# A change to a kernel

A Trainium2 kernel in raw Bass. Each change is traced through the code before it is run; then its result is given, and at the end why.

## The inputs

From the reference program:

~~~python
kernel_name = 'mk_xattn_ffn_d1_seqx_r4_3b9cda'
~~~

The reference program's inputs, by name, type and shape:

~~~text
x: float32 [8, 256, 512]
ctx_2048: float32 [8, 256, 512]
mask_Bx1x2048_fk1: float32 [8, 1, 512]
L0_xattn_Wq: float32 [256, 256]
L0_xattn_bq: float32 [256]
L0_xattn_Wk: float32 [256, 256]
L0_xattn_bk: float32 [256]
L0_xattn_Wv: float32 [256, 256]
L0_xattn_bv: float32 [256]
L0_ffn_router_w: float32 [8, 512]
L0_ffn_shared_gate: float32 [352, 512]
L0_ffn_shared_up: float32 [352, 512]
L0_ffn_shared_down: float32 [512, 352]
L0_ffn_w_gate: float32 [8, 352, 512]
L0_ffn_w_up: float32 [8, 352, 512]
L0_ffn_w_down: float32 [8, 512, 352]
~~~

## The kernel

This version passes the check below. Parts that the changes do not touch are left out, as marked.

~~~python
import concourse.bass as bass
from concourse import mybir
from contextlib import ExitStack
F32 = mybir.dt.float32
BF = mybir.dt.bfloat16
U32 = mybir.dt.uint32
I32 = mybir.dt.int32
ALU = mybir.AluOpType
ACT = mybir.ActivationFunctionType
AX = mybir.AxisListType
B = 8
T = 512
# ... lines 13 to 15 left out
NTILE = 23
# ... lines 17 to 23 left out
IW = (128, 128, 96)
# ... lines 25 to 27 left out
    def at(self, when, emit):
        self.items.append((when, len(self.items), emit))
# ... lines 30 to 32 left out
class Chain:
    def __init__(self, sem):
        self.sem, self.n = sem, 0
    def step(self, eng, ins):
        ins.then_inc(self.sem, 1)
        self.n += 1
        eng.wait_ge(self.sem, self.n)
def xattn_moe(nc, x, ctx, mask, maskc, wqkv, bqk, bv, sg, su, sd, we, out):
    prt = nc.dram_tensor("scr_parts", (NU, 2, 128, 3, T), BF, kind="Internal").ap()
    auxq = nc.dram_tensor("scr_auxq", (B, 9, T), BF, kind="Internal").ap()
    auxk = nc.dram_tensor("scr_auxk", (B, 12, T), BF, kind="Internal").ap()
    sums = nc.dram_tensor("scr_sums", (NU, 8, T), F32, kind="Internal").ap()
    recs = nc.dram_tensor("scr_recs", (NU, 128, 32), F32, kind="Internal").ap()
    xs = nc.dram_tensor("scr_xs", (256 * NTILE, T), BF, kind="Internal").ap()
    ys = nc.dram_tensor("scr_ys", (256 * NTILE, T), BF, kind="Internal").ap()
    stack = ExitStack()
    with stack:
        def sb(name, shape, dt):
            return stack.enter_context(nc.sbuf_tensor(name, shape, dt))
        def sem(name):
            return stack.enter_context(nc.semaphore(name))
        X = sb("X", [128, 16, T], F32)
        ident = sb("ident", [128, 128], F32)
        identb = sb("identb", [128, 128], BF)
# ... lines 57 to 60 left out
        YB0 = sb("YB0", [128, 8, T], BF)
        BIG = sb("BIG", [128, 8, 4352], BF)
        big = BIG[:, :, :].rearrange("p e n -> p (e n)")
        QK = big[:, 0:24576].rearrange("p (a b c d) -> p a b c d", a=3, b=2, c=8)
        late = big[:, 24576:34816].bitcast(F32)
        VT = late[:, 0:4096].rearrange("p (a b c d) -> p a b c d", a=2, b=4, c=16)
        FB = late[:, 4096:5120].rearrange("p (a t) -> p a t", a=2)
        E = sb("E", [128, 4, 4, T], F32)
        CT = sb("CT", [128, 2, 2, T], F32)
        XN = sb("XN", [128, 2, 2, T], F32)
        WP = sb("WP", [128, 3072], F32)
        WQ = WP[:, 0:1536].rearrange("p (a b c) -> p a b c", a=3, b=2)
        PT = WP[:, 1536:3072].bitcast(BF).rearrange("p (a b c) -> p a b c", a=2, b=3)
# ... lines 74 to 84 left out
        NMP = sb("NMP", [128, 2, 4, 12], BF)
        NT = sb("NT", [12, T], BF)
# ... lines 87 to 89 left out
        MV = sb("MV", [128, 4, 2], F32)
# ... lines 91 to 95 left out
        iotai = sb("iotai", [128, NTILE], I32)
        iotaf = sb("iotaf", [128, NTILE], F32)
# ... lines 98 to 100 left out
        ET = sb("ET", [128, NTILE], I32)
        PS = stack.enter_context(nc.psum_tensor("PS", [128, 8, T], F32))
        AVB, MIS = 6, 7
        misb = PS[0:12, MIS, :].bitcast(BF)
        qkf = QK[:, :, :, :, :].rearrange("p a b c d -> p (a b c d)")
        ef = E[:, :, :, :].rearrange("p a b c -> p (a b c)")
        MK = ef[:, 1536:1568]
        Z = ef[:, 1568:1664].rearrange("p (k t) -> p k t", k=3)
        ZP = ef[:, 1664:1808].bitcast(BF).rearrange("p (r k t) -> p r k t", r=3, k=3)
        yT = [E[:, b, :, :] for b in range(4)]
        TH = WP[:, 2048:3072].rearrange("p (a n) -> p a n", a=2)
        Y = [CT[:, :, :, :].rearrange("p a b n -> p (a b) n"), XN[:, :, :, :].rearrange("p a b n -> p (a b) n")]
        YBF = [YB0[:, 0:4, :], YB0[:, 4:8, :]] + [ML[:, 0, 2 * i:2 * i + 2, :].rearrange("p a t -> p (a t)").bitcast(BF)
                                                  .rearrange("p (a t) -> p a t", a=4) for i in range(2)]
        HS = WP[:, 0:2048].rearrange("p (r a n) -> p r a n", r=2, a=2)
        HS2 = ML[:, 1, :, :]
        H2 = (3, 0, 1, 2)
        at = [2944]
        def table(shape, dt=F32, rows=128):
            n = 1
            for k in shape:
                n *= k
            v = late[0:rows, at[0]:at[0] + n]
            at[0] += n
            if dt is not F32:
                v = v.bitcast(dt)
            return v if len(shape) == 1 else v.rearrange("p (a b) -> p a b", a=shape[0])
        LG = table([T], rows=8)
        LT, LE = table([4, 8]), table([4, 8])
        LM, LS = table([4]), table([4])
        EQ = table([4, 8])
        OH = [table([16, 8]), table([16, 8])]
        MM, PF, TT, S0, S1, PO = (table([16, 8]) for _ in range(6))
        NI = table([8], I32)
        TC, I0, I1, BX = (table([8]) for _ in range(4))
        SF = table([16])
        CM = table([NTILE, 8])
        EF = table([NTILE])
        tri, ones = table([128]), table([128])
        rv = rev8[:, :].rearrange("p (o a) -> p o a", o=1).broadcast_to([128, 4, 8])
        cf = CT[:, :, :, :].rearrange("p a b n -> p (a b n)").bitcast(BF)
        xf = XN[:, :, :, :].rearrange("p a b n -> p (a b n)").bitcast(BF)
# ... lines 143 to 154 stand in the diff
            "dch", "pch", "ach", "gu", "te", "th", "h", "lg", "dn", "de", "ba", "y", "le", "rx", "out", "c1")}
        s_x = [sem(f"x{i}") for i in range(B)]
        s_ct = [sem(f"ct{i}") for i in range(2)]
        s_mb = [sem(f"mb{i}") for i in range(2)]
        s_pw = [sem(f"pw{i}") for i in range(2)]
        s_ld = [sem(f"ld{i}") for i in range(3)]
        s_nl = [sem(f"nl{i}") for i in range(2)]
        s_u = [sem(f"u{i}") for i in range(2)]
        s_ys = [sem(f"ys{i}") for i in range(2)]
        s_xs = [sem(f"xs{i}") for i in range(2)]
        s_g = [sem(f"gth{i}") for i in range(8)]
        pe, act, dve, pool, sp = (Queue() for _ in range(5))
        dch, pch = Chain(s["dch"]), Chain(s["pch"])
        uses = []
        for w in range(NU):
            uses += [(w - 3 + 8.6 / 32, ("q", w)), (w - 3 + 16.6 / 32, ("k", w)), (w - 2 + 28.6 / 32, ("v", w))]
        for g in range(NG):
            uses.append(((g // 2 - 1 + 24.5 / 32) if g % 2 == 0 else (g // 2 + 4.5 / 32), ("n", g)))
        uses.sort()
        mi = {name: i for i, (_, name) in enumerate(uses)}
        mt = {name: t for t, name in uses}
        def load_x(b):
            return lambda e: e.dma_start(X[:, 2 * b:2 * b + 2, :], x[b].rearrange("(o p) t -> p o t", p=128))\
                .then_inc(s_x[b], 16)
        def load_source(e, b):
            e.dma_start(CT[:, b % 2, :, :], ctx[b].rearrange("(o p) t -> p o t", p=128)).then_inc(s_ct[b % 2], 16)
        def load_mask(e, b):
            e.dma_start(MB[:, b % 2, :], mask[b:b + 1, :].broadcast_to([128, T])).then_inc(s_mb[b % 2], 16)
        def load_one(e):
            load_x(1)(e)
            load_source(e, 1)
            load_mask(e, 1)
        def sp_setup(e):
# ... lines 188 to 201 left out
            e.dma_start(auxk[:, 0:3, :].rearrange("b r t -> b (r t)"), ef[0:8, 0:768].bitcast(BF))\
                .then_inc(s["axw"], 16)
            e.dma_start(auxk[:, 9:12, :].rearrange("b r t -> b (r t)"), ef[0:8, 768:1536].bitcast(BF))\
# ... lines 205 to 208 left out
        def fill_slots(i):
            def f(e):
                if i == 0:
                    e.wait_ge(s["fz"], 1)
                e.dma_start(xs[256 * i:256 * i + 256].rearrange("(a p) t -> p a t", p=128), YB0[:, 0:2, :])\
                    .then_inc(s["fill"], 16)
            return f
        for i in range(NTILE):
            sp.at(3.27 + .5 * i, fill_slots(i))
# ... lines 218 to 221 left out
        sp.at(0.01, load_tm)
        for b in range(2, B):
            sp.at(2 * b - 6 + .02, load_x(b))
# ... lines 225 to 228 left out
        sp.at(10.02, load_shared)
        sp.at(-20, sp_setup)
        def load_expert(i):
            def emit(e):
                e.dma_start(BIG[:, i, :], we[i]).then_inc(s["we"], 16)
            return emit
        def pool_setup(e):
            e.memset(mhalf[:, :], -0.5)
            e.memset(zero[:, :], 0.0)
            e.memset(YB0[:, 0:2, :], 0.0).then_inc(s["fz"], 1)
            e.memset(ident[:, :], 0.0).then_inc(s["id"], 1)
            e.wait_ge(s["id"], 1)
            e.affine_select(out=ident[:, :], in_=ident[:, :], compare_op=ALU.not_equal, fill=1.0, base=0,
                            pattern=[[-1, 128]], channel_multiplier=1).then_inc(s["id"], 1)
            e.memset(identb[:, :], 0.0).then_inc(s["id"], 1)
            e.wait_ge(s["id"], 3)
            e.affine_select(out=identb[:, :], in_=identb[:, :], compare_op=ALU.not_equal, fill=1.0, base=0,
                            pattern=[[-1, 128]], channel_multiplier=1).then_inc(s["id"], 1)
            e.iota(iotai[:, :], [[1, NTILE]], base=0, channel_multiplier=0).then_inc(s["id"], 1)
# ... lines 248 to 250 left out
            e.tensor_scalar(rev8[:, :], iotaf[:, 0:8], -1.0, 8.0, ALU.mult, ALU.add).then_inc(s["id"], 1)
# ... lines 252 to 255 left out
        def dve_aux(e):
            e.memset(ef[0:8, 0:768].bitcast(BF), -1000.0)
            e.memset(ef[0:8, 768:1536].bitcast(BF), 1.0)
            e.wait_ge(s["msk"], 16)
            e.tensor_scalar(Z[:, 0, :], MK[:, :], -1.0, -1000.0, ALU.add, ALU.mult)
            e.tensor_scalar(Z[:, 1, :], MK[:, :], 1.0, None, ALU.mult)
            dch.step(e, e.tensor_scalar(Z[:, 2, :], MK[:, :], -1.0, 1000000.0, ALU.add, ALU.mult))
# ... lines 263 to 267 left out
        def norm(n, tA, tP, tB, tN):
            k = 2 if n < 8 else 4
            x0 = 2 * n if n < 8 else 4 * (n - 8)
            def stage_a(e):
# ... lines 272 to 279 left out
                for i in range(k):
                    ins = e.bn_aggr(MV[:, i, :], ST6[:, i, :])
                dch.step(e, ins)
                e.tensor_scalar(VE[:, 0:k], MV[:, 0:k, 1], 1e-5, None, ALU.add).then_inc(s["lnA"], 1)
# ... lines 284 to 288 left out
            def stage_b(e):
# ... lines 290 to 293 left out
                dch.step(e, e.tensor_tensor(t, r, r, ALU.mult))
                dch.step(e, e.tensor_tensor(t, t, VE[:, 0:k], ALU.mult))
                dch.step(e, e.tensor_scalar(t, t, -0.5, 1.5, ALU.mult, ALU.add))
                dch.step(e, e.tensor_tensor(rr, r, t, ALU.mult))
                e.scalar_tensor_tensor(NMR[:, n % 2, 0:k], MV[:, 0:k, 0], -1.0, rr, ALU.mult, ALU.mult)\
                    .then_inc(s["lnB"], 1)
            def normalise(e):
                e.wait_ge(s["lnB"], n + 1)
                if n < 8:
                    if n >= 2:
                        e.wait_ge(s["mm"], mi["q", 2 * n - 3] + 1)
                    dst = XN[:, n % 2, :, :]
                else:
                    if n >= 10:
                        e.wait_ge(s["gu"], tuse[n - 10] + 1)
                        e.wait_ge(s["ba"], n - 9)
                        e.wait_ge(s["yb"], n - 9)
                    else:
                        e.wait_ge(s["mm"], mi["v" if n == 8 else "q", 15] + 1)
                    dst = Y[n % 2]
                for i in range(k):
                    ins = e.activation(dst[:, i, :], X[:, x0 + i, :], ACT.Identity,
                                       bias=NMR[:, n % 2, i:i + 1], scale=RR[:, n % 2, i:i + 1])
                ins.then_inc(s["xn"], 1)
# ... lines 318 to 321 left out
        def project_qk(w, i):
# ... lines 323 to 325 left out
            def mm(kt):
                def emit(e):
                    if kt == 0:
                        e.wait_ge(s["me"], mi[name])
                        if i == 0:
                            e.wait_ge(s["xn"], b + 1)
                        else:
                            e.wait_ge(s_ct[b % 2], 16 * (b // 2 + 1))
                        if w == 0:
                            e.wait_ge(s["w1"], 16) if i else e.wait_ge(s["w"], 32)
                    src = XN[:, b % 2, kt, :] if i == 0 else CT[:, b % 2, kt, :]
                    ins = e.matmul(PS[:, MIS, :], WQ[:, i, kt, 128 * o:128 * o + 128], src,
                                   start=(kt == 0), stop=(kt == 1))
                    if kt == 1:
                        ins.then_inc(s["mm"], 1)
                return emit
            pe.at(t0, mm(0))
            pe.at(t0 + 4 / 32, mm(1))
            def evac(e):
                e.wait_ge(s["mm"], mi[name] + 1)
                if w:
                    e.wait_ge(s["fr%d" % i], w)
                if w == 0 and i == 0:
                    e.wait_ge(s["w"], 32)
                    e.activation(bqkc[:, 0:2], bqkc[:, 0:2], ACT.Copy, scale=0.25).then_inc(s["c1"], 1)
                    e.wait_ge(s["c1"], 1)
                e.activation(FB[:, i, :], PS[:, MIS, :], ACT.Identity, bias=bqkc[:, 2 * i + o:2 * i + o + 1],
                             scale=1.0 if i else 0.25)\
                    .then_inc(s["me"], 1)
            act.at(t0 + 5.2 / 32, evac)
# ... lines 356 to 358 left out
            def split(e):
# ... lines 360 to 372 left out
                e.tensor_tensor(t1, FB[:, i, :], MB[:, b % 2, :], ALU.mult).then_inc(fr, 1)
                e.wait_ge(fr, w + 1)
                z = zero[:, 0:1].broadcast_to([128, T])
                chain.step(e, e.tensor_tensor(PT[:, i, 0, :], t1, z, ALU.add))
                chain.step(e, e.tensor_tensor(t1, t1, PT[:, i, 0, :], ALU.subtract))
                chain.step(e, e.tensor_tensor(PT[:, i, 1, :], t1, z, ALU.add))
# ... lines 379 to 383 left out
            sp.at(t0 + 15 / 32, write)
        def load_unit(w):
# ... lines 386 to 403 left out
            sp.at(w - 2 + 1 / 32, emit)
        def project_v(w):
# ... lines 406 to 408 left out
            def mm(j):
                def emit(e):
                    if j == 0:
                        e.wait_ge(s["me"], mi[name])
                        e.wait_ge(s_ct[b % 2], 16 * (b // 2 + 1))
                        if w == 0:
                            e.wait_ge(s["w2"], 16)
                    st = 2 * half + j
                    for kt in range(2):
                        ins = e.matmul(PS[:, MIS, 256 * j:256 * j + 256], CT[:, b % 2, kt, 128 * st:128 * st + 128],
                                       WQ[:, 2, kt, :], start=(kt == 0), stop=(kt == 1))
                    if j == 1:
                        ins.then_inc(s["mm"], 1)
                return emit
            pe.at(t0, mm(0))
            pe.at(t0 + 4 / 32, mm(1))
            def evac(e):
                e.wait_ge(s["mm"], mi[name] + 1)
                if w == 0:
                    e.wait_ge(s["cst"], 32)
                    e.wait_ge(s["vt1"], 1)
                if b >= 2:
                    e.wait_ge(s["av"], 16 * (b - 1))
                for j in range(2):
                    ins = e.tensor_tensor(VT[:, b % 2, 2 * half + j, :, 0:16],
                                          PS[:, MIS, 256 * j:256 * j + 256].rearrange("p (h d) -> p h d", d=16),
                                          bvB[:, :].rearrange("p (h d) -> p h d", d=16), ALU.add)
                    if j == 0:
                        ins.then_inc(s["vv"], 1)
                ins.then_inc(s["me"], 1)
            dve.at(t0 + 5.2 / 32, evac)
            def scale(e):
                e.wait_ge(s["vv"], w + 1)
                e.wait_ge(s["me"], mi[name] + 1)
                for j in range(2):
# ... lines 444 to 446 left out
                    ins = e.tensor_tensor(v, v, m, ALU.mult)
                    ins.then_inc(s["vs"], 1)
            pool.at(t0 + 5.5 / 32, scale)
        def load_ctx(b):
            def emit(e):
                e.wait_ge(s["mm"], mi["v", 2 * b - 3] + 1)
# ... lines 453 to 456 left out
            sp.at(mt["v", 2 * b - 3] + 4 / 32, emit)
        def scores_max(g):
            u, h0 = g // 2, 4 * (g % 2)
            t0 = g / 2 - 1
            for n in range(16):
                hh, tt = n // 4, n % 4
                N = 16 * g + n
                def mm(e, hh=hh, tt=tt, n=n, N=N):
                    if n == 0 and g % 2 == 0:
                        e.wait_ge(s_ld[u % 3], 14 * 16 * (u // 3 + 1))
                    if N >= 2:
                        e.wait_ge(s["mx"], N - 1)
                    e.matmul(PS[:, N % 2, :], QK[0:NX, qb(u), 0, h0 + hh, 128 * tt:128 * tt + 128],
                             QK[0:NX, qb(u), 1, h0 + hh, :], start=True, stop=True).then_inc(s["S"], 1)
                def mx(e, hh=hh, tt=tt, n=n, N=N):
                    e.wait_ge(s["S"], N + 1)
                    e.tensor_reduce(MX[:, g % 2, 4 * tt + hh:4 * tt + hh + 1], PS[:, N % 2, :], AX.X, ALU.max)\
                        .then_inc(s["mx"], 1)
                pe.at(t0 + (n - n % 4 + SP[n % 4]) / 32, mm)
                dve.at(t0 + (n + .9) / 32, mx)
            def split(e):
# ... lines 478 to 482 left out
                if g >= 2:
                    e.wait_ge(s["mm"], mi["n", g - 2] + 1)
                p = NMP[:, g % 2, :, :]
                r = NR[:, :].rearrange("p (t h) -> p t h", t=4)
                dch.step(e, e.tensor_scalar(NR[:, :], MX[:, g % 2, :], -1.0, None, ALU.mult))
# ... lines 488 to 492 left out
            def turn(e):
# ... lines 494 to 497 left out
                for tt in range(4):
                    ins = e.transpose(misb[:, 128 * tt:128 * tt + 128], NMP[:, g % 2, tt, :], identb[:, :])
                ins.then_inc(s["mm"], 1)
            pe.at(mt["n", g], turn)
            def evac(e):
                e.wait_ge(s["mm"], mi["n", g] + 1)
                if g:
                    e.wait_ge(s_nl[(g - 1) % 2], 16 * ((g - 1) // 2 + 1))
                e.activation(NT[:, :], misb[:, 0:T], ACT.Copy).then_inc(s["me"], 1)
                e.wait_ge(s["me"], mi["n", g] + 1)
                e.wait_ge(s_ld[u % 3], 14 * 16 * (u // 3 + 1))
                e.dma_start(QK[NX:NK, qb(u), 0, h0:h0 + 4, :], NT[:, :]).then_inc(s_nl[g % 2], 16)
            act.at(mt["n", g] + 1.2 / 32, evac)
        def attend(g):
            u, h0, b = g // 2, 4 * (g % 2), g // 4
            t0 = g / 2
            for st in range(4):
                for hh in range(4):
                    k = 16 * g + 4 * st + hh
                    xi = k // 2
                    def mm(e, st=st, hh=hh, k=k, xi=xi):
                        if st == 0 and hh == 0:
                            e.wait_ge(s_nl[g % 2], 16 * (g // 2 + 1))
                        if k % 2 == 0 and xi >= 2:
                            e.wait_ge(s["ex"], xi - 1)
                        ins = e.matmul(PS[:, 2 + 2 * (xi % 2) + k % 2, :],
                                       QK[0:NK, qb(u), 1, h0 + hh, 128 * st:128 * st + 128],
                                       QK[0:NK, qb(u), 0, h0 + hh, :], start=True, stop=True)
                        if k % 2 == 1:
                            ins.then_inc(s["ST"], 1)
                    pe.at(t0 + (4 * st + STP[hh]) / 32, mm)
                for j in range(2):
                    xi = 8 * g + 2 * st + j
                    def ex(e, st=st, j=j, xi=xi):
# ... lines 532 to 534 left out
                        elif xi == 0:
                            e.wait_ge(s["axw"], 17 * 16)
                        bank = 2 + 2 * (xi % 2)
                        e.activation(E[:, st, 2 * j:2 * j + 2, :], PS[:, bank:bank + 2, :], ACT.Exp)\
                            .then_inc(s["ex"], 1)
                    act.at(t0 + (4 * st + 2 * j + 2) / 32, ex)
                def av(e, st=st):
# ... lines 542 to 547 left out
                    for hh in range(4):
                        ins = e.matmul(PS[32 * hh:32 * hh + 32, AVB, :],
                                       VT[:, b % 2, st, 4 * (g % 4) + hh, :], E[:, st, hh, :],
                                       start=(st == 0), stop=(st == 3))
                    ins.then_inc(s["av"], 1)
                pe.at(t0 + (4 * st + 4 + AVP) / 32, av)
            def evac(e):
                e.wait_ge(s["av"], 4 * g + 4)
                if g >= 2:
                    e.wait_ge(s_u[g % 2], 80 * (g // 2))
                e.activation(U[:, g % 2, :], PS[:, AVB, :], ACT.Copy).then_inc(s["ave"], 1)
            act.at(t0 + 20.2 / 32, evac)
# ... lines 560 to 569 left out
            sp.at(t0 + 21.5 / 32, move)
        def finish_unit(u):
# ... lines 572 to 579 left out
            sp.at(t0 + 3 / 32, read)
            def recip(e):
# ... lines 582 to 587 left out
                e.tensor_tensor(RC[:, :], RC[:, :], TM[:, b, :], ALU.mult).then_inc(s["rc"], 1)
# ... lines 589 to 597 left out
            sp.at(t0 + 16.5 / 32, spread)
            def add(e):
# ... lines 600 to 603 left out
                pch.step(e, e.tensor_tensor(RB[:, :], A[:, u % 2, :], RB[:, :], ALU.mult))
                e.tensor_tensor(X[:, u, :], X[:, u, :], RB[:, :], ALU.add).then_inc(s["a"], 1)
            pool.at(t0 + 24 / 32, add)
# ... lines 607 to 630 left out
        hq = {q: i for i, q in enumerate([q for q in guq if q[0] == "G"])}
        dq = {q: i for i, q in enumerate([q for q in seq + last if q[0] in "RDC"])}
        ndq = len(dq) - len(last)
        tuse = {blk: gi["T", blk, 1] for blk in range(4)}
        base, dt_ = 17.0, 1 / 32
        tb = base + len(seq) * dt_ + 1
        def when(item):
            if item in last:
                return tb + NTILE + 2.1 + last.index(item) * 2.5
            return base + seq.index(item) * dt_
        def wait_pair(e, q):
            i = gi[q] - 2
            if i >= 0:
# ... lines 644 to 646 left out
                else:
                    e.wait_ge(s["h"], hq[p] + 1)
        def bc(ap, n=4):
            return ap.rearrange("p (a o) -> p a o", o=1).broadcast_to([128, n, 8])
        def turn_block(blk, j):
            item = ("T", blk, j)
            pair = 2 * (gi[item] % 2)
            def mm(e):
                if blk == 0 and j == 0:
                    e.wait_ge(s["mx"], 16 * NG)
                    e.wait_ge(s["ex"], 8 * NG)
                    e.wait_ge(s["ave"], NG)
                    e.wait_ge(s["me"], len(uses))
                wait_pair(e, item)
                e.wait_ge(s["xn"], 8 + blk + 1)
                for k in (2 * j, 2 * j + 1):
                    for nt in range(4):
                        ins = e.transpose(PS[:, pair + k % 2, 128 * nt:128 * nt + 128],
                                          Y[blk % 2][:, nt, 128 * k:128 * k + 128], ident[:, :])
                ins.then_inc(s["gu"], 1)
            pe.at(when(item), mm)
            def evac(e):
                e.wait_ge(s["gu"], gi[item] + 1)
                if blk == 0 and j == 0:
                    e.wait_ge(s["av"], 4 * NG)
                e.activation(yT[blk][:, 2 * j:2 * j + 2, :], PS[:, pair:pair + 2, :], ACT.Copy).then_inc(s["te"], 1)
            act.at(when(item) + .5 * dt_, evac)
        def shared_gate_up(blk, it):
            item = ("G", blk, it)
            pair = 2 * (gi[item] % 2)
            w = IW[it]
            def mm(e):
                wait_pair(e, item)
                e.wait_ge(s["te"], 2 * (blk + 1))
                if blk == 0:
                    e.wait_ge(s["sw"], 48)
                wide = w + 8 if it == 2 else w
                for k in range(4):
                    e.matmul(PS[0:wide, pair, :], sgw[:, k, 128 * it:128 * it + wide], yT[blk][:, k, :],
                             start=(k == 0), stop=(k == 3))
                for k in range(4):
                    ins = e.matmul(PS[0:w, pair + 1, :], suw[:, k, 128 * it:128 * it + w], yT[blk][:, k, :],
                                   start=(k == 0), stop=(k == 3))
                ins.then_inc(s["gu"], 1)
            pe.at(when(item), mm)
            def tanh(e):
                e.wait_ge(s["gu"], gi[item] + 1)
                if it == 2:
# ... lines 695 to 698 left out
                    e.activation(LG, PS[96:104, pair, :], ACT.Copy).then_inc(s["lg"], 1)
                if hq[item] >= 2:
                    e.wait_ge(s["h"], hq[item] - 1)
# ... lines 702 to 704 left out
                e.activation(TH[0:w, hq[item] % 2, :], PS[0:w, pair, :], ACT.Tanh, scale=0.5).then_inc(s["th"], 1)
            act.at(when(item) + .5 * dt_, tanh)
            def hidden(e):
                e.wait_ge(s["th"], hq[item] + 1)
                if it == 2:
# ... lines 710 to 716 left out
                else:
                    if blk >= 2:
                        e.wait_ge(s["h"], hq[item])
                        dst = E[0:w, 1, 2 * (blk - 2) + it, :]
                    else:
                        e.wait_ge(s["mm"], len(uses))
                        e.wait_ge(s_pw[0], 16 * NU)
                        dst = HS[0:w, blk, it, :]
                e.scalar_tensor_tensor(dst, TH[0:w, hq[item] % 2, :], 1.0, PS[0:w, pair + 1, :],
                                       ALU.add, ALU.mult).then_inc(s["h"], 1)
            dve.at(when(item) + .7 * dt_, hidden)
        def router(blk):
            item = ("R", blk)
            r = dq[item]
            bank = 4 + r % 4
            t = slice(4 * blk, 4 * blk + 4)
            def mm(e):
                e.wait_ge(s["lg"], blk + 1)
                if r >= 4:
                    e.wait_ge(s["de"], r - 3)
                for nt in range(4):
                    ins = e.transpose(PS[:, bank, 8 * nt:8 * nt + 8], LG[:, 128 * nt:128 * nt + 128],
                                      ident[0:8, 0:8])
                ins.then_inc(s["dn"], 1)
            pe.at(when(item), mm)
            def top2(e):
                e.wait_ge(s["dn"], r + 1)
                e.wait_ge(s["de"], r)
                e.wait_ge(s["av"], 4 * NG)
                e.tensor_copy(LT, PS[:, bank, 0:32].rearrange("p (a b) -> p a b", a=4)).then_inc(s["de"], 1)
                e.wait_ge(s["de"], r + 1)
# ... lines 748 to 750 left out
                dch.step(e, e.tensor_reduce(LS, LE, AX.X, ALU.add))
                dch.step(e, e.reciprocal(LS, LS))
                dch.step(e, e.tensor_tensor(LE, LE, bc(LS), ALU.mult))
                for c in range(2):
# ... lines 755 to 757 left out
                    dch.step(e, e.tensor_tensor(EQ, EQ, rv, ALU.mult))
                    dch.step(e, e.tensor_reduce(LM, EQ, AX.X, ALU.max))
                    dch.step(e, e.tensor_tensor(OH[c][:, t, :], rv, bc(LM), ALU.is_equal))
                    if c == 0:
                        dch.step(e, e.scalar_tensor_tensor(LE, OH[0][:, t, :], -2.0, LE, ALU.mult, ALU.add))
# ... lines 763 to 767 left out
        def route():
            item = ("C",)
            r = dq[item]
            bank = 4 + r % 4
            def total(e):
                e.tensor_tensor(MM, OH[0], OH[1], ALU.add).then_inc(s["M"], 1)
            dve.at(when(("R", 3)) + .75 * dt_, total)
            def mm(e):
                e.wait_ge(s["M"], 1)
                e.wait_ge(s["tr"], 4)
                if r >= 4:
                    e.wait_ge(s["de"], r - 3)
                m = MM.rearrange("p a b -> p (a b)")
                e.matmul(PS[:, bank, 0:128], tri, m, start=True, stop=True)
                e.matmul(PS[:, bank, 128:256], ones, m, start=True, stop=True).then_inc(s["dn"], 1)
            pe.at(when(item), mm)
            def slots(e):
                st = dch.step
                e.wait_ge(s["dn"], r + 1)
                e.wait_ge(s["de"], r)
                e.tensor_copy(PF, PS[:, bank, 0:128].rearrange("p (a b) -> p a b", a=16))
                e.tensor_copy(TT, PS[:, bank, 128:256].rearrange("p (a b) -> p a b", a=16)).then_inc(s["de"], 1)
                e.wait_ge(s["de"], r + 1)
                def running(src, a, b, n):
                    d = 1
                    while d < n:
                        dst = a if src is not a else b
                        e.tensor_copy(dst[:, 0:d], src[:, 0:d])
                        st(e, e.tensor_tensor(dst[:, d:n], src[:, d:n], src[:, 0:n - d], ALU.add))
# ... lines 797 to 800 left out
                e.tensor_scalar(NI, s_[:, 15, :], 255.0, None, ALU.add)
# ... lines 802 to 806 left out
                st(e, e.tensor_scalar(BX, BX, 256.0, None, ALU.mult))
                st(e, e.tensor_tensor(PO, PO, PF, ALU.add))
                st(e, e.tensor_tensor(PO, PO, BX.rearrange("p (o a) -> p o a", o=1).broadcast_to([128, 16, 8]),
                                      ALU.add))
                for i in range(2):
                    st(e, e.tensor_tensor(OH[i], OH[i], PO, ALU.mult))
                    st(e, e.tensor_reduce(SF, OH[i], AX.X, ALU.add))
                    st(e, e.tensor_copy(SL[:, i, :], SF))
                st(e, e.tensor_tensor(CM, bc(iotaf[:, :], NTILE),
                                      inc.rearrange("p (o a) -> p o a", o=1).broadcast_to([128, NTILE, 8]),
                                      ALU.is_ge))
                st(e, e.tensor_reduce(EF, CM, AX.X, ALU.add))
                e.tensor_scalar(ET[:, :], EF, 7.0, 4352.0, ALU.min, ALU.mult).then_inc(s["rt"], 1)
            dve.at(when(item) + .7 * dt_, slots)
            def scatter(e):
                e.wait_ge(s["rt"], 1)
                e.wait_ge(s["yb"], 4)
                load_expert(7)(e)
                for i in range(16):
                    for c in range(2):
                        e.indirect_dma_start(xs, bass.IndirectOffsetOnAxis(ap=SL[:, c, i:i + 1], axis=0),
                                             YBF[i // 4][:, i % 4, :], None).then_inc(s["sc"], 16)
            pool.at(when(item) + .8 * dt_, scatter)
        def constants(e):
            e.wait_ge(s["av"], 4 * NG)
            e.memset(tri, 1.0).then_inc(s["tr"], 1)
            e.memset(ones, 1.0).then_inc(s["tr"], 1)
            e.wait_ge(s["tr"], 2)
            e.affine_select(out=tri, in_=tri, compare_op=ALU.is_gt, fill=0.0, base=0,
                            pattern=[[1, 128]], channel_multiplier=-1).then_inc(s["tr"], 2)
        pool.at(base + .01, constants)
        def shared_down(blk, nt):
            item = ("D", blk, nt)
            r = dq[item]
            bank = 4 + r % 4
            def mm(e):
                if nt == 0:
                    e.wait_ge(s["h"], hq["G", blk, 1] + 1)
                    e.wait_ge(s["h"], hq["G", blk, 0] + 1)
# ... lines 846 to 851 stand in the diff
                for it in range(3):
                    h = HS2[0:96, H2[blk], n] if it == 2 else \
                        HS[:, blk, it, n] if blk < 2 else E[:, 1, 2 * (blk - 2) + it, n]
                    ins = e.matmul(PS[:, bank, :], h, sdw[0:IW[it], it, :], start=(it == 0), stop=(it == 2))
                ins.then_inc(s["dn"], 1)
            pe.at(when(item), mm)
            def evac(e):
                e.wait_ge(s["dn"], r + 1)
                e.wait_ge(s["ba"], blk + 1)
                acc = X[:, 4 * blk + nt, :]
                e.scalar_tensor_tensor(acc, PS[:, bank, :], 0.5, acc, ALU.mult, ALU.add).then_inc(s["de"], 1)
            dve.at(when(item) + .7 * dt_, evac)
        def add_base(blk):
            def f(e):
                e.wait_ge(s["xn"], 8 + blk + 1)
                for nt in range(4):
                    ins = e.tensor_tensor(X[:, 4 * blk + nt, :], X[:, 4 * blk + nt, :], Y[blk % 2][:, nt, :], ALU.add)
                ins.then_inc(s["ba"], 1)
            return f
        def narrow(blk):
            def f(e):
                e.wait_ge(s["xn"], 8 + blk + 1)
                if blk == 0:
                    e.wait_ge(s["fill"], 16 * NTILE)
                if blk == 2:
                    e.wait_ge(s["fr0"], NU)
                    e.wait_ge(s["fr1"], NU)
                if blk == 3:
                    e.wait_ge(s["ave"], NG)
                    e.wait_ge(s_u[0], 80 * NU)
                    e.wait_ge(s_u[1], 80 * NU)
                e.activation(YBF[blk], Y[blk % 2], ACT.Copy).then_inc(s["yb"], 1)
            return f
        for q in seq + last:
            if q[0] == "T":
                turn_block(q[1], q[2])
            elif q[0] == "G":
                shared_gate_up(q[1], q[2])
            elif q[0] == "R":
                router(q[1])
            elif q[0] == "D":
# ... lines 893 to 899 left out
        norm(11, t0 + .8 * dt_, t0 + .85 * dt_, t0 + .9 * dt_, when(("G", 1, 2)) + .6 * dt_)
        act.at(when(("T", 0, 1)) + .55 * dt_, narrow(0))
        act.at(when(("T", 1, 1)) + .55 * dt_, narrow(1))
        act.at(when(("G", 2, 2)) + .55 * dt_, narrow(2))
        act.at(when(("G", 3, 2)) + .55 * dt_, narrow(3))
        pool.at(14.9, add_base(0))
        pool.at(15.2, add_base(1))
        pool.at(t0 + .9 * dt_, add_base(2))
        pool.at(t0 + .95 * dt_, add_base(3))
        def early_expert(i):
            def f(e):
                e.wait_ge(s["ST"], 16 * (14 if i == 0 else 15 if i <= 2 else 16))
                if i >= 5:
                    e.wait_ge(s["av"], 4 * NG)
                load_expert(i)(e)
            return f
        for i in range(7):
            pool.at(15.3 if i == 0 else 16.02 + i / 1000 if i < 5 else 16.95 + i / 1000, early_expert(i))
        expert, regs = {}, []
        def load_slots(j):
            def f(e):
                if j == 0:
                    e.wait_ge(s["sc"], 16 * 32)
                    e.wait_ge(s["ba"], 3)
                    e.wait_ge(s["yb"], 3)
                    e.wait_ge(s["gu"], tuse[2] + 1)
                if j >= 2:
                    e.wait_ge(s["xt"], j - 1)
                e.dma_start(XS[j % 2], xs[256 * j:256 * j + 256].rearrange("(a p) t -> p a t", p=128))\
# ... lines 929 to 965 stand in the diff
                        if not regs:
                            regs.extend(e.alloc_register(f"expert{i}") for i in range(8))
                        e.reg_load(regs[0:n], ET[0:1, j:j + n])
# ... lines 969 to 1033 stand in the diff
            n = 2 * i + c
            def f(e):
                if n == 0:
                    e.wait_ge(s_ys[0], 16 * ((NTILE + 1) // 2))
                    e.wait_ge(s_ys[1], 16 * (NTILE // 2))
                    e.wait_ge(s["h"], len(hq))
                if n >= 8:
                    e.wait_ge(s["ga"], n - 7)
                e.indirect_dma_start(GB[:, n % 8, :], None, ys,
                                     bass.IndirectOffsetOnAxis(ap=SL[:, c, i:i + 1], axis=0)).then_inc(s_g[n % 8], 16)
            pool.at(te + n, f)
            def add(e):
                e.wait_ge(s_g[n % 8], 16 * (n // 8 + 1))
                if c == 0:
                    e.wait_ge(s["de"], dq["D", i // 4, i % 4] + 1)
                if c:
                    e.wait_ge(s["ga"], n)
                e.scalar_tensor_tensor(X[:, i, :], GB[:, n % 8, :], M8[:, i, c:c + 1], X[:, i, :],
                                       ALU.mult, ALU.add).then_inc(s["ga"], 1)
            dve.at(te + n + .5, add)
            if c:
                def store(e):
                    e.wait_ge(s["ga"], n + 1)
                    e.dma_start(out[i // 2, 128 * (i % 2):128 * (i % 2) + 128, :], X[:, i, :]).then_inc(s["out"], 16)
                sp.at(te + n + .7, store)
        for i in range(16):
            for c in range(2):
                gather(i, c)
        sp.at(1000, lambda e: e.wait_ge(s["out"], 16 * 16))
        block = stack.enter_context(nc.Block())
        @block.sync
        def _(eng):
            sp.run(eng)
# ... lines 1067 to 1078 left out
def kernel(**inputs):
# ... lines 1080 to 1093 left out
    arrays = {
# ... lines 1095 to 1104 left out
        "we": c(np.stack([np.concatenate([rows(g).reshape(128, -1), rows(u).reshape(128, -1), down(d)], axis=1)
# ... lines 1106 to 1114 left out
~~~

## The check

Each version is built for the chip and then run in the instruction-level simulator with its race detector on. The run must end, and the outputs must be finite and agree with the reference within bounds. A version can fail by a data race, a semaphore race, a deadlock, NaN or inf, wrong values, a read of memory that it has not written, or a refusal by the build. The simulator fills memory that was never written with NaN and refuses most reads of bytes that still belong to an earlier tile. The race detector takes semaphore waits and drains, with what follows from them, as order. Queue order serves between TensorE's matmuls and transposes, except in the row-tile case below; on another engine it does not order a compute instruction's write after an earlier compute instruction's read, whatever the distance. It also counts as data races, when nothing orders them, two engines on one PSUM bank and 32-partition quadrant, reads included; two matmuls from different row tiles of one tiling mode into one bank and quadrant; and two Pool instructions in which different Q7 cores both read or both write the same 16 partitions, the cores being counted from each operand's start partition. A wait on an engine's compute instruction covers its earlier compute instructions. Most reads of SBUF or PSUM bytes last written under another tensor's name are refused, padding included.

## Change 1, to the kernel above

~~~diff
--- before.py
+++ after.py
@@ -143,12 +143,13 @@
         XS = [cf[:, 1024 * i:1024 * i + 1024].rearrange("p (a n) -> p a n", a=2) for i in range(2)]
         XT = [cf[:, 2048 + 1024 * i:3072 + 1024 * i].rearrange("p (k n) -> p k n", k=4) for i in range(2)]
         YS = [xf[:, 1024 * i:1024 * i + 1024].rearrange("p (a n) -> p a n", a=2) for i in range(2)]
-        HE = [xf[:, 2048 + 768 * i:2816 + 768 * i].rearrange("p (k n) -> p k n", k=3) for i in range(2)]
+        HT = [xf[:, 2048 + 768 * i:2816 + 768 * i].rearrange("p (k n) -> p k n", k=3) for i in range(2)]
+        HE = E[:, 2, 0, 0:384].bitcast(BF).rearrange("p (a n) -> p a n", a=2)
         GB = E[:, 0, 0:4, :].rearrange("p a t -> p (a t)").bitcast(BF).rearrange("p (a t) -> p a t", a=8)
         def qb(u):
             return (u % 3 - 1) % 3
         s = {n: sem(n) for n in (
-            "we", "fill", "fz", "tr", "M", "rt", "sc", "yb", "xt", "xte", "g2", "th2", "h2", "d2", "de2", "ga",
+            "we", "fill", "fz", "tr", "M", "rt", "sc", "yb", "xt", "xte", "g2", "th2", "h2", "d2", "de2", "ga", "hp", "ht", "hte",
             "w1", "w2", "tm", "fr0", "fr1", "pt0", "pt1",
             "w", "sw", "msk", "ax", "axw", "id", "vt1", "cst", "S", "mx", "nm", "nmt", "nmc", "ST", "ex", "av",
             "ave", "mm", "me", "qk", "vv", "vs", "fr", "pt", "sr", "rc", "rw", "rb", "a", "lnA", "lnP", "lnB", "xn",
@@ -846,6 +847,7 @@
                 if item == last[0]:
                     e.wait_ge(s["de2"], 2 * NTILE)
                     e.wait_ge(s["xte"], NTILE)
+                    e.wait_ge(s["hte"], 2 * NTILE)
                 if r >= 4:
                     e.wait_ge(s["de"], r - 3)
                 n = slice(128 * nt, 128 * nt + 128)
@@ -929,37 +931,36 @@
                     .then_inc(s_xs[j % 2], 16)
             sp.at(tb + j - 1.5, f)
         def turn_slots(j):
-            bank = PS[:, 6 + j % 2, :].bitcast(BF)
+            bank = PS[:, 6, :].bitcast(BF)
             def mm(e):
                 e.wait_ge(s_xs[j % 2], 16 * (j // 2 + 1))
                 if j == 0:
                     e.wait_ge(s["de"], ndq)
                     e.wait_ge(s["id"], 4)
-                if j >= 2:
-                    e.wait_ge(s["xte"], j - 1)
+                else:
+                    e.wait_ge(s["xte"], j)
                 for k in range(4):
                     for a in range(2):
                         ins = e.transpose(bank[:, 256 * k + 128 * a:256 * k + 128 * a + 128],
                                           XS[j % 2][:, a, 128 * k:128 * k + 128], identb[:, :])
                 ins.then_inc(s["xt"], 1)
-            pe.at(tb + j - .35, mm)
+            pe.at(tb + j - .5, mm)
             def evac(e):
                 e.wait_ge(s["xt"], j + 1)
                 if j >= 2:
-                    e.wait_ge(s["g2"], 3 * (j - 1))
+                    e.wait_ge(s["g2"], 2 * (j - 1))
                 e.activation(XT[j % 2], bank.rearrange("p (k n) -> p k n", k=4), ACT.Copy).then_inc(s["xte"], 1)
-            act.at(tb + j - .25, evac)
-        def gate_up(j, it):
-            q = 3 * j + it
-            bank, w = q % 4, IW[it]
+            act.at(tb + j - .4, evac)
+        def gate_up(j, a):
+            q = 2 * j + a
             def mm(e):
                 if q == 0:
                     e.wait_ge(s["h"], len(hq))
                     e.wait_ge(s["we"], 16 * NE)
                     e.wait_ge(s["rt"], 1)
-                if q >= 4:
-                    e.wait_ge(s["h2"], q - 3)
-                if it == 0:
+                if q >= 2:
+                    e.wait_ge(s["h2"], q - 1)
+                if a == 0:
                     e.wait_ge(s["xte"], j + 1)
                     if j % 8 == 0:
                         n = min(8, NTILE - j)
@@ -969,65 +970,88 @@
                     expert[j] = e.snap(regs[j % 8], min_val=0, max_val=7 * 4352)
                 for c in range(2):
                     for k in range(4):
-                        o = 1408 * c + 352 * k + 128 * it
-                        ins = e.matmul(PS[0:w, bank, 256 * c:256 * c + 256],
-                                       big[:, bass.ds(expert[j] + o, w)],
-                                       XT[j % 2][:, k, :], start=(k == 0), stop=(k == 3))
+                        ins = e.matmul(PS[:, 2 * a + c, 0:352], XT[j % 2][:, k, 128 * a:128 * a + 128],
+                                       big[:, bass.ds(expert[j] + (1408 * c + 352 * k), 352)],
+                                       start=(k == 0), stop=(k == 3))
                 ins.then_inc(s["g2"], 1)
-            pe.at(tb + j + it / 3, mm)
+            pe.at(tb + j + .25 * a, mm)
             def tanh(e):
                 e.wait_ge(s["g2"], q + 1)
-                if q >= 4:
-                    e.wait_ge(s["h2"], q - 3)
-                elif q == 0:
+                if q >= 2:
+                    e.wait_ge(s["h2"], q - 1)
+                else:
                     e.wait_ge(s["h"], len(hq))
-                e.activation(TH4[0:w, q % 4, :], PS[0:w, bank, 0:256], ACT.Tanh, scale=0.5).then_inc(s["th2"], 1)
-            act.at(tb + j + it / 3 + .2, tanh)
+                e.activation(TH[:, a, 0:352], PS[:, 2 * a, 0:352], ACT.Tanh, scale=0.5).then_inc(s["th2"], 1)
+            act.at(tb + j + .25 * a + .2, tanh)
             def hidden(e):
+                if q == 0:
+                    e.wait_ge(s["h"], len(hq))
+                    e.memset(HE[:, :, 352:384], 0.0).then_inc(s["hp"], 1)
                 e.wait_ge(s["th2"], q + 1)
-                if it == 0 and j >= 2:
-                    e.wait_ge(s["d2"], 2 * (j - 1))
-                elif q == 0:
+                if q >= 2:
+                    e.wait_ge(s["ht"], q - 1)
+                e.scalar_tensor_tensor(HE[:, a, 0:352], TH[:, a, 0:352], 1.0, PS[:, 2 * a + 1, 0:352],
+                                       ALU.add, ALU.mult).then_inc(s["h2"], 1)
+            dve.at(tb + j + .25 * a + .3, hidden)
+        def turn_hidden(j, a):
+            q = 2 * j + a
+            bank = PS[:, 7, :].bitcast(BF)[:, 0:768].rearrange("p (k a n) -> p k a n", k=3, a=2)
+            def mm(e):
+                if q == 0:
+                    e.wait_ge(s["hp"], 1)
+                    e.wait_ge(s["de"], ndq)
+                else:
+                    e.wait_ge(s["hte"], q)
+                e.wait_ge(s["h2"], q + 1)
+                for k in range(3):
+                    ins = e.transpose(bank[:, k, a, :], HE[:, a, 128 * k:128 * k + 128], identb[:, :])
+                ins.then_inc(s["ht"], 1)
+            pe.at(tb + j + (.52 if a == 0 else .8), mm)
+            def evac(e):
+                e.wait_ge(s["ht"], q + 1)
+                if q == 0:
                     e.wait_ge(s["ba"], 4)
                     e.wait_ge(s["yb"], 4)
                     e.wait_ge(s["gu"], tuse[3] + 1)
-                e.scalar_tensor_tensor(HE[j % 2][0:w, it, :], TH4[0:w, q % 4, :], 1.0, PS[0:w, bank, 256:512],
-                                       ALU.add, ALU.mult).then_inc(s["h2"], 1)
-            dve.at(tb + j + it / 3 + .3, hidden)
+                if q >= 4:
+                    e.wait_ge(s["d2"], q - 3)
+                e.activation(HT[j % 2][:, :, 128 * a:128 * a + 128], bank[:, :, a, :], ACT.Copy)\
+                    .then_inc(s["hte"], 1)
+            act.at(tb + j + (.62 if a == 0 else .85), evac)
         def down(j, a):
             r = 2 * j + a
-            bank = 4 + r % 2
             def mm(e):
-                e.wait_ge(s["h2"], 3 * (j + 1))
+                e.wait_ge(s["hte"], r + 1)
                 if r >= 2:
                     e.wait_ge(s["de2"], r - 1)
                 for it in range(3):
-                    w = IW[it]
-                    o = 2816 + 512 * it
-                    ins = e.matmul(PS[:, bank, :], HE[j % 2][0:w, it, 128 * a:128 * a + 128],
-                                   big[0:w, bass.ds(expert[j] + o, 512)],
+                    ins = e.matmul(PS[:, 4 + a, :], HT[j % 2][:, it, 128 * a:128 * a + 128],
+                                   big[:, bass.ds(expert[j] + (2816 + 512 * it), 512)],
                                    start=(it == 0), stop=(it == 2))
                 ins.then_inc(s["d2"], 1)
-            pe.at(tb + j + 1 + (.1 if a == 0 else .43), mm)
+            pe.at(tb + j + 1 + (.6 if a == 0 else .85), mm)
             def evac(e):
                 e.wait_ge(s["d2"], r + 1)
+                if r == 0:
+                    e.wait_ge(s["ba"], 4)
+                    e.wait_ge(s["yb"], 4)
+                    e.wait_ge(s["gu"], tuse[3] + 1)
                 if j >= 2 and a == 0:
                     e.wait_ge(s_ys[j % 2], 16 * (j // 2))
-                e.tensor_scalar(YS[j % 2][:, a, :], PS[:, bank, :], 0.5, None, ALU.mult).then_inc(s["de2"], 1)
-            dve.at(tb + j + 1 + (.35 if a == 0 else .68), evac)
+                e.tensor_scalar(YS[j % 2][:, a, :], PS[:, 4 + a, :], 0.5, None, ALU.mult).then_inc(s["de2"], 1)
+            dve.at(tb + j + 1 + (.75 if a == 0 else 1.0), evac)
             if a == 1:
                 def store(e):
                     e.wait_ge(s["de2"], r + 1)
                     e.dma_start(ys[256 * j:256 * j + 256].rearrange("(a p) t -> p a t", p=128), YS[j % 2])\
                         .then_inc(s_ys[j % 2], 16)
-                sp.at(tb + j + 1.8, store)
-        TH4 = WP[:, 2048:3072].rearrange("p (a n) -> p a n", a=4)
+                sp.at(tb + j + 2.1, store)
         for j in range(NTILE):
             load_slots(j)
             turn_slots(j)
-            for it in range(3):
-                gate_up(j, it)
             for a in range(2):
+                gate_up(j, a)
+                turn_hidden(j, a)
                 down(j, a)
         te = tb + NTILE + 3.0
         def gather(i, c):
~~~

### Trace

1. The hunks in order.
 - Names: `HE` becomes `HT`, two slots of [128, 3, 256] in `xf`. A new `HE` of [128, 2, 384] bf16 lies in `E[:, 2, 0, 0:384]`. Semaphores `hp`, `ht`, `hte` are added.
 - `shared_down`: the first of `last` also waits `hte` at 2*NTILE = 46.
 - `turn_slots`: bank 6 only, waits on `xte` every trip, `g2` counted by two.
 - `gate_up(j, a)`: tokens become stationary, weights moving; banks 2a and 2a+1, 352 columns. `TH` replaces `TH4`.
 - `hidden` writes `HE`; `turn_hidden` goes through bank 7 into `HT`.
 - `down`: bank 4+a, K = 128 in all three steps. Times move, and the store goes to +2.1.

2. Shapes. `E[:, 2, 0, 0:384]` is 384 fp32, so 768 bf16, split 2 x 384. `xf` holds 4096 bf16; `YS` takes 0:2048, `HT` takes 2048:3584. Bank 7 uses 768 of 1024 bf16, as k=3, a=2, n=128. A gate output is 352 fp32 of the bank's 512. Bank 6 takes 4 x 256 = 1024 bf16, the whole bank. All fit. About 110 semaphores are named, under the 256 on the core, of which some are reserved.

3. Weight offsets. Gate at 352k, up at 1408+352k, the last ending at 1408+1056+352 = 2816; down from 2816 to 4352. With expert 7 the top is 8*4352, the end of `big`. The old gate offset `352 * k + 128 * it` reads the same layout, now in one run. The moving width of 352 is under 512, and a register-offset moving operand already stood in the old `down`. Stationary `XT[..., 128a:128a+128]` yields tokens on partitions, and the result [token, 352] is what `HE[:, a, 0:352]` expects.

4. Is K = 128 in the third down step sound? HE columns 352:384 are zeroed by `e.memset(HE[:, :, 352:384], 0.0)`, and no later write covers them, so HT rows 96 to 127 at it=2 are zero. The weight rows 96 to 127 come from `down(d)`, whose body is left out; the `concatenate(..., axis=1)` beside `reshape(128, -1)` forces 128 rows, so those bytes are loaded. Their values are not printed; any finite padding multiplies by zero. The PE waits `hp` before its first read of the pad.

5. Is the new HE free of older users? `E[:, 2]` is `yT[2]`, read by the matmuls of G(2, it). The DVE waits `h` at `len(hq)` before the memset; each `h` follows `th`, which follows `gu`, so those reads are complete. G outputs of blocks 2 and 3 at `it` 0 and 1 go to `E[:, 1]`, and `GB` is `E[:, 0]`. Nothing printed in `last` reads `E[:, 2]`. Closed by the `h` wait.

6. HT and YS overlay `Y[1]`. HT is written by ACT: at q == 0 it waits `ba` 4, `yb` 4 and `gu` at `tuse[3] + 1`, which covers the Pool add, ACT's own narrowing read and the PE transposes. YS is now first written by DVE without the old waits in `hidden`; `if r == 0` in the down evacuation has the same three. The move is complete.

7. Gate banks. q=0 waits all `h`, so banks 0 to 3 are evacuated. q=2 waits `h2` >= 1: hidden(0) read bank 1, and by its `th2` wait tanh(0) read bank 0. At q=20 (`h2` >= 19) hidden(18) is done; at q=45, `h2` >= 44, hidden(43). Tanh reads bank 2a and hidden reads 2a+1, so ACT and DVE never share one within a pair. TH slot a is rewritten under the same `h2` >= q-1; q=0 and q=1 both take the `h` branch. `scalar_tensor_tensor` has one PSUM input, within the Trainium skill's limit of one for VectorE.

8. HE reuse: hidden(q) waits `ht` >= q-1, so transpose(q-2) has read the slot. q=2 needs 1, q=45 needs 44. PE reads slot a after `h2` >= q+1. Closed.

9. Bank 7 holds both halves; can PE write half 1 while ACT reads half 0? turn_hidden(q) waits `hte` >= q, so the previous evacuation is over. Bank 6: `xte` >= j likewise. For the first use, both follow `de` >= `ndq`, which also clears banks 4 and 5 for down on the PE queue. Transposes write bf16 in unit-step runs of 128 from 4-byte boundaries, the form that the skill's PSUM page finds placed right, and nothing accumulates there. ACT's bf16 PSUM reads are element-aligned and its outputs are in SBUF.

10. HT reuse: evac(q) waits `d2` >= q-3, so down(q-4), the same slot and half, is done; q=4 needs 1, q=45 needs 42. Down r waits `hte` >= r+1, then `de2` >= r-1 for bank 4+a. For r=2 that is evac(0), the same bank. XT reuse: j=2 waits `g2` >= 2, both gates of slot 0; j=22 waits 42. `XS` keeps `xt` >= j-1.

11. Does any queue put a waiter ahead of its source? Offsets within trip j:
 - PE: gates 0 and .25, slots(j+1) .5, turn .52, down(j-1,0) .6, turn .8, down(j-1,1) .85.
 - ACT: tanh .2 and .45, XT(j+1) .6, HT .62 and .85.
 - DVE: hidden .3 and .55, down evac(j-1) .75 and 1.0.
 Turn 0 (.52) needs hidden .3 and last trip's HT at -.15. Turn 1 (.8) needs HT .62 and hidden .55. HT 1 is at .85, after .8. Down(j-1,1) needs `de2` from evac(j-2,1) at 0. Gate (j+1,0) needs XT at .6 and hidden(j,0) at .3. Every source is earlier, so no cycle is formed.

12. Ends. Store(22) is at 24.1 after evac at 24.0; `last[0]` is at 25.1 and the gathers at 26.0. `last` reuses banks 4 to 7 after `de2` 46, `xte` 23 and `hte` 46, so all four are drained. SP's load_slots(j) at j-1.5 needs `xt` from turn_slots(j-2) at j-2.5. ACT's wait for `ba` 4 depends only on work placed before the loop.

13. Registers: at j=8 `reg_load` rewrites regs[7] before down(7) at 8.6. `expert[j]` is an `e.snap(...)` value, and the old down(7) at 8.1 also ran after gate 8 at 8.0. Down(j,1) at j+1.85 still precedes gate j+2, so the number of values alive does not grow. `a == 0` sets it before a=1 uses it.

14. New semaphores have one incrementing engine each: `hp` DVE, `ht` PE, `hte` ACT. No increment can be confused with another's. No printed line still uses `TH4` or a `g2` count by threes.

15. Every checked dependency holds. The riskiest new access is the shared bank 7, closed by `e.wait_ge(s["hte"], q)`; next is HE over `yT[2]`, closed by the `h` wait. The remaining doubt is the unprinted padding of `down(d)`. The forecast is a pass.

Verdict before the run: it passes the check (chance of passing: 88 in 100).

### Result

The version passed the check.

## Why change 1 passed

A near version failed with a data race:

~~~text
PsumBankConflict: PSUM bank conflict (core 0): PE WRITE(PS) and the earlier Activation READ(PS) both use PSUM bank 7, partitions 0-31, and nothing orders them: the earlier instruction is Activation instruction #454 and engine PE is only synchronized with Activation instructions through #452.
Prior Instruction I-8156 : ACT Activation wait:S[gu]>=12 out=[dt.bfloat16@XN_set+2048:[[4096, 128], [256, 3], [1, 128]]] in=[dt.bfloat16@PS_set+7168:[[8192, 128], [256, 3], [1, 128]], 0, 1, 0] func=ActivationFunctionType.Copy  update:S[hte]++1
[cut]
~~~

From that version to this one:

~~~diff
--- before.py
+++ after.py
@@ -1001,7 +1001,7 @@
                     e.wait_ge(s["hp"], 1)
                     e.wait_ge(s["de"], ndq)
+                else:
+                    e.wait_ge(s["hte"], q)
                 e.wait_ge(s["h2"], q + 1)
-                if q >= 2:
-                    e.wait_ge(s["hte"], q - 1)
                 for k in range(3):
                     ins = e.transpose(bank[:, k, a, :], HE[:, a, 128 * k:128 * k + 128], identb[:, :])
~~~

The place most likely to break is PSUM bank 7, new in `turn_hidden`. Both token halves share it: PE transposes half `a` into `bank[:, k, a, :]` and ACT copies each half to `HT`. The halves occupy different columns but the same partitions, and the PSUM skill page makes bank and quadrant the unit of collision, disjoint columns included.

This version keeps the two engines apart with `else: e.wait_ge(s["hte"], q)`: transpose q starts only after evacuation q-1 has completed, for every q from 1 to 45.

The near version waited `if q >= 2: e.wait_ge(s["hte"], q - 1)`, which covers evacuation q-2, the last reader of the same columns, but not q-1, the last reader of the bank. The message shows that gap: the ACT copy with `update:S[hte]++1` reads bank 7 as instruction #454, and PE "is only synchronized with Activation instructions through #452". The copy's `wait:S[gu]>=12` is the last wait of the `q == 0` branch in `evac`, so it is likely evacuation 0 against transpose 1, which had no `hte` wait there.

The rule comes from the skill page, and the check states the same. On a chip the near version could raise `PSUM_COLLISION` (not run).

The trace in hindsight. Step 9 decided it: it asked whether PE can write one half of bank 7 while ACT reads the other and closed it with `hte` >= q, the very line the near version lacked. Step 15 named the same access as riskiest.

Recounted, the counts of steps 7, 8 and 10 hold. Step 1 overstates one point in "waits on `xte` every trip": trip 0 waits on `de` and `id` instead, as step 9 allows for, and the verdict does not rest on it.

Step 4 left the padding values from `down(d)` open because its body is left out; the pass settles that they do no harm in the simulator. Step 13 leans on how `e.snap` keeps values alive, which no printed line shows; the pass settles that for this build.

To carry over. When two halves of a tile come to share one PSUM bank, check that the writing engine waits for the other engine's latest access to that bank and quadrant, not merely the latest access to its own columns.
